# A change to a kernel

A Trainium2 kernel in raw Bass. Each change is traced through the code before it is run; then its result is given, and at the end why.

## The kernel

This version passes the check below. Parts that the changes do not touch are left out, as marked.

~~~python
import concourse.bass as bass
from concourse import mybir
from contextlib import ExitStack
def xattn_moe_kernel(
    nc: bass.Bass,
    x: bass.AP,
    ctx_kn: bass.AP,
    gate_kn: bass.AP,
    e_bias: bass.AP,
    w_gu: bass.AP,
    w_down: bass.AP,
# ... lines 12 to 18 stand in the diff
    ALU = mybir.AluOpType
    ACT = mybir.ActivationFunctionType
    X = mybir.AxisListType.X
    P = 128
    T, H = x.shape
    BATCH = ctx_kn.shape[0]
    E = gate_kn.shape[1]
    I = w_down.shape[1]
    GU = 2 * I
    C = T // P
    CPB = C // BATCH
    HC = C // 2
# ... lines 31 to 37 stand in the diff
    SW = [min(P, IS - a) for a in range(0, IS, P)]
    NS = len(SW)
    TH = T // 2
    assert E & (E - 1) == 0
    assert I0 <= P and I % 2 == 0
    MAX_SLOTS = (T * TOPK + E * (P - 1)) // P
    R = 4
    LAST = 4
    CL = C // LAST
    BLOCK = 8
    QUADS = -(-MAX_SLOTS // R)
    AHEAD = R + 2
    COLS = max(R * QUADS + AHEAD, R * (QUADS + 1) + 3)
# ... lines 51 to 53 left out
    with ctx:
        def sb(name, shape, dt=fp32):
            return ctx.enter_context(nc.sbuf_tensor(name, shape, dt))
        def sem(name):
            return ctx.enter_context(nc.semaphore(name))
        ident = sb("ident", [P, P])
        ident_bf = sb("ident_bf", [P, P], bf16)
        ones_bf = sb("ones_bf", [P, P], bf16)
        tri_bf = sb("tri_bf", [P, P], bf16)
        trie_bf = sb("trie_bf", [E, 2, E], bf16)
# ... lines 64 to 72 stand in the diff
        gate_sb = sb("gate_sb", [P, KB, E])
        bias_sb = sb("bias_sb", [P, E])
# ... lines 75 to 82 left out
        early = sb("early", [P, 3 * C * H])
# ... lines 84 to 107 left out
        x1 = sb("x1", [P, C, H])
        xf = sb("xf", [P, C, H])
        xfT = sb("xfT", [P, KB, T])
        scores = sb("scores", [P, C, E])
# ... lines 112 to 117 left out
        gmask = sb("gmask", [P, C * NGROUP])
        masked = sb("masked", [P, C, E])
# ... lines 120 to 126 stand in the diff
        ntl = sb("ntl", [E, 1])
        ntl_bf = sb("ntl_bf", [E, P], bf16)
        nh_bf = sb("nh_bf", [E, 2], bf16)
        has = sb("has", [E, 1])
        base = sb("base", [P, E])
        cum_col = sb("cum_col", [E, 2])
        pos = sb("pos", [P, C, E])
# ... lines 134 to 136 left out
        posj_h = sb("posj_h", [P, C, 8], fp16)
        posp_h = sb("posp_h", [P, C, 8], fp16)
# ... lines 139 to 148 stand in the diff
        quad_tab = sb("quad_tab", [1, QUADS + 1, 2, R], i32)
        used_tab = sb("used_tab", [1, E + 1], i32)
        first_tab = sb("first_tab", [1, E + 1], i32)
        sizes = sb("sizes", [1, 2], i32)
        quads_f = sb("quads_f", [1, 2])
        last_used = sb("last_used", [1, 1])
        s_silu = early[:, 3 * C * H - 2 * TH:3 * C * H].rearrange("p (b t) -> p b t", b=2)
# ... lines 156 to 168 stand in the diff
        gu_lo = sb("gu_lo", [P, 2, KB * GU], fp32r)
        silu = early_t[:, 0:2 * I].rearrange("p (b i) -> p b i", b=2)
# ... lines 171 to 177 stand in the diff
        ld_c, ld_gate, ld_bias, ld_sh = (sem(n) for n in ("ld_c", "ld_gate", "ld_bias", "ld_sh"))
        cqs_ok, dqq_ok, qs_ok, qv_ok, cq2_ok = (sem(n) for n in ("cqs_ok", "dqq_ok", "qs_ok", "qv_ok", "cq2_ok"))
        made = sem("made")
        dve = sem("dve")
        ln_var, ln_std = sem("ln_var"), sem("ln_std")
        camax_ok, camaxT_ok, cmx_v, cmx_ok, cbc_ok = (sem(n) for n in ("camax_ok", "camaxT_ok", "cmx_v", "cmx_ok", "cbc_ok"))
        cv_ok, cm_ok, cq_ok, t_ok, tx_ok = (sem(n) for n in ("cv_ok", "cm_ok", "cq_ok", "t_ok", "tx_ok"))
        xq_ok, xqT_ps, xqT_ok, att_ps, att_used = (sem(n) for n in ("xq_ok", "xqT_ps", "xqT_ok", "att_ps", "att_used"))
        xf_ok, xfT_ps, xfT_ok, logit_ps, score_ok = (sem(n) for n in ("xf_ok", "xfT_ps", "xfT_ok", "logit_ps", "score_ok"))
        mask_ok, cnt_ps, ntl_ok, cum_ps = (sem(n) for n in ("mask_ok", "cnt_ps", "ntl_ok", "cum_ps"))
        ohs_ok, ohj_ok, ohp_ok = (sem(n) for n in ("ohs_ok", "ohj_ok", "ohp_ok"))
        tab_ps, ge_ok, slot_ps, regs_ok, tabs_ok = (sem(n) for n in ("tab_ps", "ge_ok", "slot_ps", "regs_ok", "tabs_ok"))
        rows_st, cw_ok, zero_ok = sem("rows_st"), sem("cw_ok"), sem("zero_ok")
        sh_fin_v = sem("sh_fin_v")
        sh_gu, sh_act, sh_up, sh_int, sh_out, sh_outc, sh_fin = (
            sem(n) for n in ("sh_gu", "sh_act", "sh_up", "sh_int", "sh_out", "sh_outc", "sh_fin"))
# ... lines 194 to 209 stand in the diff
            return dram[0:T, 0:(cols or dram.shape[1])].rearrange("(c p) h -> p c h", p=P)
        ATT_BUFFER = [0, 1, 2, 0, 1, 0, 1, 0]
# ... lines 212 to 218 stand in the diff
                    with eng.Fori(first, first + BLOCK, 2) as pair:
# ... lines 220 to 226 stand in the diff
            eng.dma_start(d_ring[:, r, :, :], w_down[bass.ds(e, 1), :, :].rearrange("a (s p) h -> p (a s) h", p=I0)).then_inc(d_in[r], 16)
        def quads_of(eng):
            return eng.value_load(sizes[0:1, 0:1], min_val=1, max_val=QUADS)
        SLOT_ROWS = [(0, COLS), (COLS, COLS), (2 * COLS, E + 1), (2 * COLS + E + 1, E + 1)]
        SHARED = ["u0", "u1", "u2", "d0", "u3", "d1", "u4", "d2", "u5", "d3", "d4", "d5", "d6", "d7"]
        ONE_HOTS_AT = {"u3": [0], "d1": [1, 2], "u4": [3, 4], "d2": [5, 6], "u5": [7]}
        def gather(pool, r):
            pool.wait_ge(rows_st, 48)
            pool.sem_inc(pool_go, 1)
# ... lines 236 to 242 stand in the diff
        def vector_out(v, c):
            v.wait_ge(sh_out, c + 1)
            v.tensor_tensor(fin[:, c, :], OB[c % 2][:, 0:H], x1[:, c, :], ALU.add).then_inc(sh_fin_v, 1)
        def shared_out(act, c):
            act.wait_ge(sh_out, c + 1)
            if c >= 2:
                act.wait_ge(sh_fin, c - 1)
            act.activation(s_out[:, c % 2, :], OB[c % 2][:, 0:H], ACT.Copy).then_inc(sh_outc, 1)
        def rows_high(act, b):
            act.activation(r_hi[:, b, :, :], XT[b][:, 0:H].rearrange("p (k t) -> p k t", k=KB), ACT.Copy).then_inc(rhi_ok, 1)
        def number(eng, register):
            return eng.snap(register, min_val=0, max_val=E - 1)
        def four_registers(eng, name):
            return [eng.alloc_register(f"{name}{r}") for r in range(R)]
        def load_quad(eng, registers, quad, numbers_only=False):
            part = quad_tab[0:1, bass.ds(quad, 1), (1 if numbers_only else 0):2, :]
            eng.load(registers, part.rearrange("p q a r -> p (q a r)"))
        def weights_high(act, nth, b):
            act.activation(gu_hi[:, b:b + 1, :], gu_ring[:, bass.ds(nth % R, 1), :], ACT.Copy).then_inc(ghi_ok, 1)
        def weights_low(v, nth, b, count):
            v.wait_ge(ghi_ok, count)
            v.tensor_tensor(gu_lo[:, b:b + 1, :], gu_ring[:, bass.ds(nth % R, 1), :], gu_hi[:, b:b + 1, :].bitcast(fp32),
                            ALU.subtract).then_inc(glo_ok, 1)
        def rows_low(v, b, count):
# ... lines 267 to 274 stand in the diff
            v.tensor_tensor(inter[:, b, :], silu[:, b, :], GB[b][:, I:GU], ALU.mult).then_inc(inter_ok, 1)
        def shared_gate(act, u):
# ... lines 277 to 280 left out
            act.activation(s_silu[0:w, u % 2, :], bank[2 + 2 * (u % 2)][0:w, :], ACT.Silu).then_inc(sh_act, 1)
            act.activation(s_up[0:w, u % 2, :], bank[3 + 2 * (u % 2)][0:w, :], ACT.Copy).then_inc(sh_up, 1)
        @block.sync
        def _(sp):
            for h in range(2):
                sp.dma_start(x_sb[:, h * HC:(h + 1) * HC, :],
                             x[h * HC * P:(h + 1) * HC * P, :].rearrange("(c p) n -> p c n", p=P)).then_inc(ld_x[h], 16)
            sp.dma_start(c_sb[:, :, :], ctx_kn.rearrange("b (k p) n -> p (b k) n", p=P)).then_inc(ld_c, 16)
            sp.dma_start(gate_sb[:, :, :], gate_kn.rearrange("(k p) e -> p k e", p=P)).then_inc(ld_gate, 16)
            sp.dma_start(bias_sb[:, :], e_bias.partition_broadcast(P)).then_inc(ld_bias, 16)
            sp.dma_start(sgu_sb[:, :, :], ws_gu).then_inc(ld_sh, 16)
            full = IS // P * P
# ... lines 293 to 303 stand in the diff
            def first_slot(n):
                return sp.value_load(first_tab[0:1, bass.ds(n, 1)], min_val=1, max_val=MAX_SLOTS)
            def announce(loaded, place, loads, there):
                sp.wait_ge(loaded[place], loads * 16)
                sp.sem_inc(there, 1)
            experts = [used_expert(r) for r in range(3)]
            for r in range(3):
                load_gu(sp, experts[r], r)
            announce(gu_in, 0, 1, gu_there)
            experts.append(used_expert(3))
            load_down(sp, experts[0], 0)
            announce(gu_in, 1, 1, gu_there)
            load_gu(sp, experts[3], 3)
            load_down(sp, experts[1], 1)
            announce(gu_in, 2, 1, gu_there)
            announce(d_in, 0, 1, down_there)
            load_down(sp, experts[2], 2)
            announce(gu_in, 3, 1, gu_there)
# ... lines 322 to 329 stand in the diff
            sp.wait_ge(glo_ok, first)
            load_gu(sp, e, 0)
            with sp.Fori(0, E // R - 1) as i:
                with sp.If(i < rings):
                    e, first = used_expert(i * R + R), first_slot(i * R + 1)
                    for r in range(R):
                        e_next, first_next = used_expert(i * R + (R + r + 1)), first_slot(i * R + (r + 2))
                        sp.wait_ge(glo_ok, first_next)
                        load_gu(sp, e_next, (r + 1) % R)
                        announce(gu_in, r, i + 2, gu_there)
                        sp.wait_ge(out_ps, first)
                        load_down(sp, e, r)
                        announce(d_in, (r - 1) % R, i + (1 if r == 0 else 2), down_there)
# ... lines 343 to 348 stand in the diff
            def step(ins):
                steps[0] += 1
                ins.then_inc(made, 1)
            def cut(t, pattern, mult, op, fill):
                pool.affine_select(out=t, in_=t, compare_op=op, fill=fill, base=0, pattern=pattern,
                                   channel_multiplier=mult).then_inc(made, 1)
                steps[0] += 1
            step(pool.memset(ident[:, :], 0.0))
            step(pool.memset(ident_bf[:, :], 0.0))
            step(pool.memset(tri_bf[:, :], 1.0))
            step(pool.memset(trie_bf[:, :, :], 1.0))
# ... lines 360 to 366 stand in the diff
            cut(tri_bf[:, :], [[1, P]], -1, ALU.is_gt, 0.0)
            cut(trie_bf[:, :, :], [[-1, 2], [1, E]], -1, ALU.is_ge, 0.0)
            cut(tie[:, :, :], [[1, NGROUP], [-1, NGROUP]], 0, ALU.is_gt, 0.0)
            step(pool.iota(iota_row[:, :], pattern=[[1, COLS]], base=0, channel_multiplier=0,
# ... lines 371 to 384 stand in the diff
            pool.wait_ge(cq_ok, 1)
            pool.tensor_tensor(cq_flat[:, 0:HALF_C], cv[:, 0:HALF_C], cm[:, 0:HALF_C], ALU.subtract).then_inc(cq_ok, 1)
            for c in range(C):
                pool.wait_ge(t_ok, KB * (c + 1))
                pool.tensor_tensor(att[:, ATT_BUFFER[c], :], att[:, ATT_BUFFER[c], :], x_sb[:, c, :], ALU.add).then_inc(tx_ok, 1)
            for what in SHARED[:-HC]:
                n = int(what[1])
                if what[0] == "u":
# ... lines 393 to 395 left out
                    pool.tensor_tensor(s_int[0:w, n, :], s_silu[0:w, n % 2, :], s_up[0:w, n % 2, :], ALU.mult).then_inc(sh_int, 1)
                else:
                    add_chunk(pool, n)
# ... lines 399 to 432 stand in the diff
            act.activation(std[:, :], var_e[:, :], ACT.Sqrt).then_inc(ln_std, 1)
            act.wait_ge(cqs_ok, 1)
            act.wait_ge(ld_c, 16)
            for s in range(C * KB):
                a, n = s // KB, s % KB
                act.activation(cv[:, s * P:(s + 1) * P], c_sb[:, a, n * P:(n + 1) * P], ACT.Copy,
                               scale=cqs[:, s:s + 1]).then_inc(cv_ok, 1)
            act.wait_ge(qs_ok, 2)
            for s in range(C, C * KB):
                c, k = s // KB, s % KB
                act.activation(qv[:, s * P:(s + 1) * P], ln[:, c, k * P:(k + 1) * P], ACT.Copy,
                               scale=qs[:, s:s + 1]).then_inc(qv_ok, 1)
# ... lines 445 to 447 left out
            for h in range(2):
                act.wait_ge(xqT_ps, h + 1)
                act.activation(xqT[:, h * HC:(h + 1) * HC, :, :], bank[2 + h][:, :].bitcast(bf16).rearrange(
                    "p (c k t) -> p c k t", c=HC, k=KB), ACT.Copy).then_inc(xqT_ok, 1)
                act.wait_ge(dqq_ok, CPB)
                for c in range(h * HC, (h + 1) * HC):
# ... lines 454 to 457 left out
                    for n in range(KB):
                        act.activation(att[:, b, n * P:(n + 1) * P], bank[ATT_BANKS[b][0]][:, n * P:(n + 1) * P], ACT.Copy,
                                       scale=dqq[:, c, 0, n:n + 1]).then_inc(t_ok, 1)
                    if c == HC + 1:
                        second_root(0)
            for h in range(2):
                for b in range(h * HC // 2, (h + 1) * HC // 2):
                    act.wait_ge(xfT_ps, b + 1)
                    act.activation(xfT[:, :, 2 * b * P:(2 * b + 2) * P].rearrange("p k (c t) -> p c k t", t=P),
                                   bank[b % 2][:, :].rearrange("p (c k t) -> p c k t", c=2, k=KB), ACT.Copy).then_inc(xfT_ok, 1)
# ... lines 468 to 470 left out
                act.activation(scores[:, h * HC:(h + 1) * HC, :], bank[4 + h][:, 0:HC * E].rearrange(
                    "p (c e) -> p c e", c=HC), ACT.Sigmoid).then_inc(score_ok, 1)
            for what in SHARED[:-HC]:
                if what[0] == "u":
# ... lines 475 to 480 stand in the diff
                                   scale=token1[:, c:c + 1]).then_inc(ohj_ok, 1)
            act.wait_ge(regs_ok, 1)
            quads = quads_of(act)
# ... lines 484 to 486 left out
            for f in range(2):
                nth = number(act, first_nths[f])
# ... lines 489 to 494 left out
            act.activation(silu[:, 0, :], GB[0][:, 0:I], ACT.Silu).then_inc(silu_ok, 1)
# ... lines 496 to 502 stand in the diff
                                   ACT.Copy).then_inc(iT_ok, 1)
                    act.wait_ge(rT_ps, i * R + (r + 3))
                    rows_high(act, r % 2)
                    nth = number(act, nths[r])
                    if r == R - 1:
                        load_quad(act, nths, i + 1, numbers_only=True)
                    act.wait_ge(gu_there, (nth & (E - 1)) + 1)
# ... lines 510 to 518 stand in the diff
            made_by = [0]
            def step(ins):
                made_by[0] += 1
                ins.then_inc(dve, 1)
            def settle():
                v.wait_ge(dve, made_by[0])
            def norm_stats(src, c0, c1):
# ... lines 526 to 531 left out
                v.tensor_scalar(var_e[:, c0:c1], mv[:, c0:c1, 1], LN_EPS, None, ALU.add).then_inc(ln_var, 1)
# ... lines 533 to 551 left out
            def scales(src, floor, mul, div, to):
# ... lines 553 to 556 left out
                v.tensor_scalar(mul[:, :], mul[:, :], FP8_MAX, None, ALU.mult).then_inc(to, 1)
                v.tensor_scalar(div[:, :], div[:, :], 1.0 / FP8_MAX, None, ALU.mult).then_inc(to, 1)
# ... lines 559 to 566 left out
            v.tensor_scalar(var_e[:, :], mv[:, :, 1], LN_EPS, None, ALU.add).then_inc(ln_var, 1)
# ... lines 568 to 574 left out
            v.tensor_reduce(cmx[:, :], bank[0][0:16, 0:P], X, ALU.max).then_inc(cmx_v, 1)
            v.wait_ge(cmx_v, 1)
            v.tensor_scalar(cdiag[:, :], ident[0:16, 0:16], cmx[:, 0:1], None, ALU.mult).then_inc(cmx_ok, 1)
# ... lines 578 to 587 left out
            for h in range(CPB):
                v.tensor_tensor(
                    dqq[:, h::CPB, :, :], dq[:, :].rearrange("p (c k) -> p c k", k=KB)[:, h::CPB, :].unsqueeze(3)
                    .to_broadcast([P, BATCH, KB, KB]), cdq[:, :].rearrange("p (b k n) -> p b k n", b=BATCH, k=KB),
                    ALU.mult).then_inc(dqq_ok, 1)
# ... lines 593 to 613 left out
            def attend(c):
                v.wait_ge(att_ps, 2 * c + 2)
                v.wait_ge(tx_ok, c + 1)
                for n in range(KB):
                    cols = slice(n * P, (n + 1) * P)
                    ins = v.scalar_tensor_tensor(x1[:, c, cols], bank[ATT_BANKS[ATT_BUFFER[c]][1]][:, cols], dqq[:, c, 1, n:n + 1],
                                                 att[:, ATT_BUFFER[c], cols], ALU.mult, ALU.add)
                    if n == KB - 1:
                        ins.then_inc(att_used, 1)
# ... lines 623 to 631 left out
            for c in range(HC):
                normalise(xf, x1, c).then_inc(xf_ok, 1)
# ... lines 634 to 639 left out
            for c in range(HC, C):
                normalise(xf, x1, c).then_inc(xf_ok, 1)
            v.wait_ge(ld_bias, 16)
            for h in range(2):
# ... lines 644 to 666 left out
                step(v.tensor_tensor(masked[:, cs, :].rearrange("p c (g s) -> p (c g) s", s=GSZ),
                                     choice[:, cs, :].rearrange("p c (g s) -> p (c g) s", s=GSZ),
                                     gmask[:, gs].unsqueeze(2).to_broadcast([P, HC * NGROUP, GSZ]), ALU.mult))
# ... lines 670 to 674 left out
                    step(v.match_replace(replaced[:, c, :], top8[:, c, :], masked[:, c, :], -3.0e38))
# ... lines 676 to 682 stand in the diff
            step(v.tensor_scalar(ntl[:, :], cnt[:, :], ROUND, ROUND, ALU.add, ALU.subtract))
            settle()
            step(v.tensor_scalar(has[:, :], ntl[:, :], 1.0, None, ALU.min))
            step(v.tensor_copy(ntl_bf[:, :], ntl[:, 0:1].to_broadcast([E, P])))
            v.tensor_copy(nh_bf[:, 0:1], ntl[:, :]).then_inc(ntl_ok, 1)
# ... lines 688 to 694 stand in the diff
            step(v.reciprocal(winv[:, :], wsum[:, :]))
# ... lines 696 to 712 stand in the diff
                step(v.max(pos8[:, c, :], pos[:, c, :]))
            settle()
            step(v.tensor_scalar(posj[:, :, :], pos8[:, :, :], 1.0 / P, -1.0 / P - HALF, ALU.mult, ALU.add))
            settle()
            step(v.tensor_scalar(posj[:, :, :], posj[:, :, :], ROUND, ROUND, ALU.add, ALU.subtract))
            settle()
            step(v.tensor_copy(posj_h[:, :, :], posj[:, :, :]))
            step(v.tensor_scalar(posp[:, :, :], posj[:, :, :], -float(P), -1.0, ALU.mult, ALU.add))
# ... lines 721 to 723 left out
            def register_tables():
# ... lines 725 to 737 left out
                v.tensor_scalar(sizes[:, :], quads_f[:, :], ROUND, ROUND, ALU.add, ALU.subtract).then_inc(regs_ok, 1)
# ... lines 739 to 744 stand in the diff
                v.tensor_tensor(oh_p[:, c, :, :], posp_h[:, c, :].unsqueeze(1).to_broadcast([P, P, TOPK]),
                                iota_k[:, 0:P, :], ALU.is_equal).then_inc(ohp_ok, 1)
            quads = quads_of(v)
            experts, nths = four_registers(v, "v_expert"), four_registers(v, "v_nth")
            first_experts, first_nths = four_registers(v, "v_first_expert")[:2], four_registers(v, "v_first_nth")
            load_quad(v, experts + nths, 0)
# ... lines 751 to 757 stand in the diff
            for r in range(R):
                v.tensor_copy(gidx[:, r:r + 1], idx_tab[:, r:r + 1]).then_inc(gidx_ok, 1)
            for c in range(HC, C):
                vector_out(v, c)
                if c < HC + 2:
                    weights_low(v, number(v, first_nths[c - HC]), c - HC, c - HC + 1)
# ... lines 764 to 788 stand in the diff
            pe.wait_ge(camax_ok, 1)
            pe.transpose(bank[0][0:16, 0:P], camax[:, :], ident[:, :]).then_inc(camaxT_ok, 1)
            pe.wait_ge(cmx_ok, 1)
            pe.matmul(bank[1][:, 0:16], ones_f[0:16, :], cdiag[:, :], start=True, stop=True).then_inc(cbc_ok, 1)
            for h in range(2):
                pe.wait_ge(xq_ok, h + 1)
                to = bank[2 + h][:, :].bitcast(bf16).rearrange("p (c k t) -> p c k t", c=HC, k=KB)
                for c in range(HC):
                    for k in range(KB):
                        ins = pe.transpose(to[:, c, k, :], xq[:, h * HC + c, k * P:(k + 1) * P], ident_bf[:, :])
                ins.then_inc(xqT_ps, 1)
# ... lines 800 to 810 left out
            def turn_normalised(h):
                for c in range(h * HC, (h + 1) * HC):
                    pe.wait_ge(xf_ok, c + 1)
                    for k in range(KB):
                        at = ((c % 2) * KB + k) * P
                        ins = pe.transpose(bank[(c // 2) % 2][:, at:at + P], xf[:, c, k * P:(k + 1) * P], ident[:, :])
                    if c % 2:
                        ins.then_inc(xfT_ps, 1)
            def logits(h):
                pe.wait_ge(ld_gate, 16)
                for c in range(h * HC, (h + 1) * HC):
                    pe.wait_ge(xfT_ok, c // 2 + 1)
                    at = (c - h * HC) * E
                    for k in range(KB):
                        ins = pe.matmul(bank[4 + h][:, at:at + E], xfT[:, k, c * P:(c + 1) * P], gate_sb[:, k, :],
                                        start=(k == 0), stop=(k == KB - 1))
                ins.then_inc(logit_ps, 1)
            def shared_gate_up(u):
# ... lines 829 to 834 left out
                for which in range(2):
                    for k in range(KB):
                        at = which * IS + s * P
                        ins = pe.matmul(bank[2 + which + 2 * (u % 2)][0:SW[s], :], sgu_sb[:, k, at:at + SW[s]],
                                        xfT[:, k, h * TH:(h + 1) * TH], start=(k == 0), stop=(k == KB - 1))
                ins.then_inc(sh_gu, 1)
            def shared_down(c):
                h, at = c // HC, (c % HC) * P
                pe.wait_ge(sh_int, NS * (h + 1))
                if c >= HC + 2:
                    pe.wait_ge(sh_fin_v, c - HC - 1)
                elif c >= 2:
                    pe.wait_ge(sh_outc, c - 1)
                for s in range(NS):
                    ins = pe.matmul(OB[c % 2][:, 0:H], s_int[0:SW[s], h * NS + s, at:at + P], sd_sb[0:SW[s], s, :],
                                    start=(s == 0), stop=(s == NS - 1))
                ins.then_inc(sh_out, 1)
            def counts():
# ... lines 853 to 857 left out
                for c in range(C):
                    ins = pe.matmul(bank[1][0:E, 0:1], mask_bf[:, c, :], ones_bf[:, 0:1], start=(c == 0), stop=(c == C - 1))
                ins.then_inc(cnt_ps, 1)
            def cumulate():
                pe.wait_ge(ntl_ok, 2)
                pe.matmul(bank[1][:, 0:2 * E], ntl_bf[:, :], trie_bf[:, :, :].rearrange("p a e -> p (a e)"), start=True, stop=True)
                pe.matmul(bank[1][0:E, 2 * E:2 * E + 2], trie_bf[:, 0, :], nh_bf[:, :], start=True, stop=True).then_inc(cum_ps, 1)
            def slot_experts():
                pe.wait_ge(ge_ok, 2)
                rows_of = ((ones_f[0:E, 0:1], slot_ge), (has[:, 0:1], slot_ge), (ones_f[0:E, 0:1], used_ge), (ntl[:, 0:1], used_ge))
# ... lines 868 to 874 stand in the diff
                        pe.wait_ge(ohj_ok, c + 1)
                        pe.wait_ge(ohp_ok, c + 1)
                    ins = pe.matmul(bank[0][:, 0:COLS], oh_p[:, c, :, n % 8], oh_j[:, c, :, n % 8], start=(n == 0), stop=(n == C * 8 - 1))
                ins.then_inc(tab_ps, 1)
            turn_normalised(0)
            logits(0)
            pe.wait_ge(ld_sh, 48)
# ... lines 882 to 888 stand in the diff
                    routing()
            def turn_rows(r, b):
                for k in range(KB):
                    ins = pe.transpose(XT[b][:, k * P:(k + 1) * P], rows[:, r, k * P:(k + 1) * P], ident[:, :])
                ins.then_inc(rT_ps, 1)
            def gate_up(b):
                parts = [(gu, r, k) for k in range(KB) for gu, r in ((gu_hi, r_hi), (gu_lo, r_hi), (gu_hi, r_lo))]
                for s, (gu, r, k) in enumerate(parts):
                    ins = pe.matmul(GB[b][:, 0:GU], r[:, b, k, :], gu[:, b, k * GU:(k + 1) * GU],
                                    start=(s == 0), stop=(s == len(parts) - 1))
                ins.then_inc(gu_ps, 1)
            pe.wait_ge(tabs_ok, 1)
            for f in range(2):
                pe.wait_ge(row_in[f], 16)
# ... lines 903 to 905 left out
            gate_up(0)
# ... lines 907 to 913 stand in the diff
                    turn_rows((r + 2) % R, b)
                    pe.wait_ge(inter_ok, i * R + (r + 1))
                    for s in range(2):
                        ins = pe.transpose(IT[b][0:I0, s * P:(s + 1) * P], inter[:, b, s * I0:(s + 1) * I0], ident[:, :])
                    ins.then_inc(iT_ps, 1)
                    pe.wait_ge(glo_ok, i * R + (r + 2))
                    pe.wait_ge(rT_ok, i * R + (r + 2))
                    gate_up((r + 1) % 2)
                    nth = number(pe, nths[r])
                    place = bass.ds(nth % R, 1)
                    pe.wait_ge(down_there, (nth & (E - 1)) + 1)
                    if r == R - 1:
                        pe.load(nths, nth_tab[0:1, bass.ds(i * R + R, R)])
                    pe.wait_ge(iT_ok, i * R + (r + 1))
                    for s in range(2):
                        ins = pe.matmul(OB[b][:, 0:H], iT[:, b, s, :], d_ring[:, place, s, :], start=(s == 0), stop=(s == 1))
                    ins.then_inc(out_ps, 1)
            loop_over_quads(pe, quads, quad)
def kernel(x, ctx_2048, L0_ffn_gate_w, L0_ffn_e_bias, L0_ffn_gate_proj, L0_ffn_up_proj, L0_ffn_down_proj,
# ... lines 933 to 949 left out
    host = {
        "x": xs.reshape(t, h),
        "ctx_kn": arr(ctx_2048).transpose(0, 2, 1),
        "gate_kn": gate_w.T,
# ... lines 954 to 957 left out
        "ws_down": arr(L0_ffn_shared_down_w).T,
    }
    host = {k: np.ascontiguousarray(v) for k, v in host.items()}
# ... lines 961 to 969 stand in the diff
~~~

## The check

Each version is built for the chip and then run in the instruction-level simulator with its race detector on. The run must end, and the outputs must be finite and agree with the reference within bounds. A version can fail by a data race, a semaphore race, a deadlock, NaN or inf, wrong values, a read of memory that it has not written, or a refusal by the build. The simulator fills memory that was never written with NaN and refuses most reads of bytes that still belong to an earlier tile. The race detector takes semaphore waits and drains, with what follows from them, as order. Queue order serves between TensorE's matmuls and transposes, except in the row-tile case below; on another engine it does not order a compute instruction's write after an earlier compute instruction's read, whatever the distance. It also counts as data races, when nothing orders them, two engines on one PSUM bank and 32-partition quadrant, reads included; two matmuls from different row tiles of one tiling mode into one bank and quadrant; and two Pool instructions in which different Q7 cores both read or both write the same 16 partitions, the cores being counted from each operand's start partition. A wait on an engine's compute instruction covers its earlier compute instructions. Most reads of SBUF or PSUM bytes last written under another tensor's name are refused, padding included.

## Change 1, to the kernel above

~~~diff
--- before.py
+++ after.py
@@ -12,7 +12,7 @@
     ws_gu: bass.AP,
     ws_down: bass.AP,
     xfw: bass.AP,
-    acc: list,
+    planes: bass.AP,
     out: bass.AP,
 ):
     fp32, fp32r, bf16, fp16, i32 = mybir.dt.float32, mybir.dt.float32r, mybir.dt.bfloat16, mybir.dt.float16, mybir.dt.int32
@@ -31,7 +31,7 @@
     KB = H // P
     TOPK, NGROUP, TOPG = 8, 8, 4
     GSZ = E // NGROUP
-    ROW = H + E
+    ROW = H + 2 * E
     LN_EPS, FP8_MAX, ACT_EPS, W_EPS, SCALE = 1e-5, 448.0, 1e-4, 1e-6, 2.5
     I0 = I // 2
     IS = ws_down.shape[0]
@@ -64,9 +64,9 @@
         ones_f = sb("ones_f", [P, P])
         tie = sb("tie", [P, NGROUP, NGROUP])
         iota_row = sb("iota_row", [P, COLS])
-        part_pad = sb("part_pad", [P, 1])
         token1 = sb("token1", [P, C])
-        zeros = sb("zeros", [P, ROW])
+        pad_row = sb("pad_row", [P, R, ROW])
+        token8 = sb("token8", [P, C])
         xc = sb("xc", [P, C * H + BATCH * KB * H])
         x_sb = xc[:, 0:C * H].rearrange("p (c h) -> p c h", c=C)
         c_sb = xc[:, C * H:].rearrange("p (a n) -> p a n", n=H)
@@ -120,7 +120,9 @@
         top8 = sb("top8", [P, C, 8])
         replaced = sb("replaced", [P, C, E])
         mask_bf = sb("mask_bf", [P, C, E], bf16)
-        cw = sb("cw", [P, C, E])
+        cwd = sb("cwd", [P, C, 2, E])
+        cw, dest = cwd[:, :, 0, :], cwd[:, :, 1, :]
+        maskT = sb("maskT", [E, T], bf16)
         wsum = sb("wsum", [P, C])
         winv = sb("winv", [P, C])
         cnt = sb("cnt", [E, 1])
@@ -139,10 +141,12 @@
         iota_k = sb("iota_k", [P, COLS, TOPK], fp16)
         oh_p = xc[:, 0:C * P * TOPK // 2].bitcast(fp16).rearrange("p (c q k) -> p c q k", c=C, k=TOPK)
         oh_s = early[:, 0:C * 8 * COLS // 2].bitcast(fp16).rearrange("p (c j k) -> p c j k", c=C, k=TOPK)
-        oh_j = sb("oh_j", [P, C, COLS, TOPK], fp16)
+        oh_j_f = sb("oh_j_f", [P, C * COLS * TOPK // 2])
+        oh_j = oh_j_f[:, :].bitcast(fp16).rearrange("p (c j k) -> p c j k", c=C, k=TOPK)
         slot_ge = sb("slot_ge", [E, COLS])
         used_ge = sb("used_ge", [E, E + 1])
         padv = sb("padv", [P, COLS])
+        pad_at = sb("pad_at", [P, -(-COLS // R), R])
         idx_tab = sb("idx_tab", [P, COLS], i32)
         slot_tab = sb("slot_tab", [1, 2], i32)
         nth_tab = sb("nth_tab", [1, COLS], i32)
@@ -156,13 +160,13 @@
         s_up = early_q[:, :].rearrange("p (b t) -> p b t", b=2)
         s_int = sb("s_int", [P, 2 * NS, TH])
         s_out = sb("s_out", [P, 2, H])
-        fin = sb("fin", [P, C, H])
+        fin = x1
         gu_ring = early_c[:, 0:R * KB * GU].rearrange("p (r n) -> p r n", r=R)
         d_ring = sb("d_ring", [I0, R, 2, H])
         rows = sb("rows", [P, R, ROW])
-        wcol = sb("wcol", [P, R])
+        wcol = sb("wcol", [P, 2 * R])
         gidx = sb("gidx", [P, R], i32)
-        sidx = sb("sidx", [P, R], i32)
+        sidx = sb("sidx", [P, 2 * R], i32)
         r_hi = sb("r_hi", [P, 2, KB, P], fp32r)
         r_lo = sb("r_lo", [P, 2, KB, P], fp32r)
         gu_hi = sb("gu_hi", [P, 2, KB * GU], fp32r)
@@ -171,7 +175,10 @@
         inter = early_t[:, 2 * I:4 * I].rearrange("p (b i) -> p b i", b=2)
         iT = early_c[0:I0, R * KB * GU:R * KB * GU + 4 * P].rearrange("p (b s t) -> p b s t", b=2, s=2)
         y = early_cq[:, :].rearrange("p (r h) -> p r h", r=R)
-        y0, y1 = x_sb, c_sb
+        RANKS = TOPK * H
+        s_int_f = s_int[:, :, :].rearrange("p u t -> p (u t)")
+        homes = [(early, 3), (xc, 2), (oh_j_f, 2), (s_int_f, 1)]
+        back = [home[:, n * RANKS:(n + 1) * RANKS].rearrange("p (k h) -> p k h", k=TOPK) for home, count in homes for n in range(count)]
         bank = [ctx.enter_context(nc.psum_tensor(f"bank{b}", [P, 512], fp32)) for b in range(8)]
         XT, GB, IT, OB = bank[0:2], bank[2:4], bank[4:6], bank[6:8]
         ld_x = [sem(f"ld_x{h}") for h in range(2)]
@@ -194,16 +201,16 @@
         row_in = [sem(f"row_in{r}") for r in range(R)]
         gu_in = [sem(f"gu_in{r}") for r in range(R)]
         d_in = [sem(f"d_in{r}") for r in range(R)]
-        acc_in = [sem(f"acc_in{a}") for a in range(2)]
-        acc_half = sem("acc_half")
+        y_st = [sem(f"y_st{r}") for r in range(R)]
+        maskT_ps, maskT_ok, rank_ps, rank_free = (sem(n) for n in ("maskT_ps", "maskT_ok", "rank_ps", "rank_free"))
         pool_go = sem("pool_go")
         gu_there, down_there = sem("gu_there"), sem("down_there")
         wcol_ok = sem("wcol_ok")
-        gidx_ok, sidx_ok = sem("gidx_ok"), sem("sidx_ok")
+        gidx_ok = sem("gidx_ok")
         rhi_ok, ghi_ok, glo_ok = sem("rhi_ok"), sem("ghi_ok"), sem("glo_ok")
         rT_ps, rT_ok, gu_ps, silu_ok, inter_ok, iT_ps, iT_ok, out_ps, y_ok = (
             sem(n) for n in ("rT_ps", "rT_ok", "gu_ps", "silu_ok", "inter_ok", "iT_ps", "iT_ok", "out_ps", "y_ok"))
-        acc_ld = [sem(f"acc_ld{c}") for c in range(LAST)]
+        back_in = [sem(f"back_in{c}") for c in range(C)]
         y_sum, done = sem("y_sum"), sem("done")
         block = ctx.enter_context(nc.Block())
         def chunks(dram, cols=None):
@@ -212,7 +219,7 @@
         ATT_BANKS = [(4, 6), (5, 7), (0, 1)]
         ATT_AFTER = {c: max(d for d in range(c) if ATT_BUFFER[d] == ATT_BUFFER[c])
                      for c in range(C) if ATT_BUFFER[c] in ATT_BUFFER[:c]}
-        MADE = 17
+        MADE = 19
         def loop_over_quads(eng, quads, quad):
             with eng.Fori(0, QUADS, BLOCK) as first:
                 with eng.If(first < quads):
@@ -220,7 +227,7 @@
                         for n in range(2):
                             i = (pair + n).with_bounds(min_val=0, max_val=QUADS - 1)
                             with eng.If(i < quads):
-                                quad(i)
+                                quad(i, n)
         def load_gu(eng, e, r):
             eng.dma_start(gu_ring[:, r, :], w_gu[bass.ds(e, 1), :, :].rearrange("a p n -> (a p) n")).then_inc(gu_in[r], 16)
         def load_down(eng, e, r):
@@ -236,7 +243,7 @@
             pool.indirect_dma_start(
                 out=rows[:, r, :], out_offset=None, in_=xfw,
                 in_offset=bass.IndirectOffsetOnAxis(ap=gidx[:, r:r + 1], axis=0),
-                bounds_check=T + P - 1, oob_is_err=True).then_inc(row_in[r], 16)
+                bounds_check=T + R * P - 1, oob_is_err=True).then_inc(row_in[r], 16)
         def add_chunk(pool, c):
             pool.wait_ge(sh_outc, c + 1)
             pool.tensor_tensor(fin[:, c, :], s_out[:, c % 2, :], x1[:, c, :], ALU.add).then_inc(sh_fin, 1)
@@ -267,8 +274,9 @@
             v.wait_ge(rhi_ok, count)
             v.tensor_tensor(r_lo[:, b, :, :], XT[b][:, 0:H].rearrange("p (k t) -> p k t", k=KB), r_hi[:, b, :, :].bitcast(fp32),
                             ALU.subtract).then_inc(rT_ok, 1)
-        def copy_weight(v, e, r):
-            v.tensor_copy(wcol[:, r:r + 1], rows[:, r, bass.ds(e + H, 1)]).then_inc(wcol_ok, 1)
+        def copy_weight(v, e, r, place):
+            v.tensor_copy(sidx[:, place:place + 1], rows[:, r, bass.ds(e + (H + E), 1)])
+            v.tensor_copy(wcol[:, place:place + 1], rows[:, r, bass.ds(e + H, 1)]).then_inc(wcol_ok, 1)
         def combine(v, r, count):
             v.wait_ge(silu_ok, count)
             b = r % 2
@@ -293,11 +301,11 @@
             sp.dma_start(sd_sb[:, 0:IS // P, :], ws_down[0:full, :].rearrange("(s p) h -> p s h", p=P)).then_inc(ld_sh, 16)
             sp.dma_start(sd_sb[0:IS - full, IS // P, :], ws_down[full:IS, :]).then_inc(ld_sh, 16)
             sp.wait_ge(made, MADE)
-            sp.dma_start(xfw[T:T + P, :], zeros[:, :]).then_inc(rows_st, 16)
+            sp.dma_start(xfw[T:T + R * P, :].rearrange("(r p) n -> p r n", p=P), pad_row[:, :, :]).then_inc(rows_st, 16)
             sp.wait_ge(xf_ok, C)
             sp.dma_start(chunks(xfw, H), xf[:, :, :]).then_inc(rows_st, 16)
-            sp.wait_ge(cw_ok, 1)
-            sp.dma_start(xfw[0:T, H:ROW].rearrange("(c p) h -> p c h", p=P), cw[:, :, :]).then_inc(rows_st, 16)
+            sp.wait_ge(cw_ok, 2)
+            sp.dma_start(xfw[0:T, H:ROW].rearrange("(c p) h -> p c h", p=P), cwd[:, :, :, :].rearrange("p c a e -> p c (a e)")).then_inc(rows_st, 16)
             sp.wait_ge(regs_ok, 1)
             def used_expert(n):
                 return sp.value_load(used_tab[0:1, bass.ds(n, 1)], min_val=0, max_val=E - 1)
@@ -322,8 +330,6 @@
             announce(d_in, 1, 1, down_there)
             load_down(sp, experts[3], 3)
             announce(d_in, 2, 1, down_there)
-            sp.wait_ge(sh_fin, HC)
-            sp.dma_start(chunks(acc[0])[:, 0:HC, :], fin[:, 0:HC, :]).then_inc(acc_half, 16)
             e, first = used_expert(R), first_slot(1)
             rings = sp.value_load(sizes[0:1, 1:2], min_val=0, max_val=E // R - 1)
             quads = quads_of(sp)
@@ -343,6 +349,14 @@
                         e, first = e_next, first_next
             announce(gu_in, 0, rings + 2, gu_there)
             announce(d_in, R - 1, rings + 1, down_there)
+            for r in range(R):
+                sp.wait_ge(y_st[r], quads * 16 + 16)
+            for c in range(C):
+                sp.dma_start(back[c], planes[c * TOPK * P:(c + 1) * TOPK * P, :].rearrange("(p k) h -> p k h", k=TOPK)).then_inc(back_in[c], 16)
+            for c in range(C):
+                sp.wait_ge(y_sum, c + 1)
+                sp.dma_start(out[c * P:(c + 1) * P, :], fin[:, c, :]).then_inc(done, 16)
+            sp.wait_ge(done, 16 * C)
         @block.gpsimd
         def _(pool):
             steps = [0]
@@ -360,7 +374,7 @@
             step(pool.memset(tie[:, :, :], 1.0))
             step(pool.memset(ones_bf[:, :], 1.0))
             step(pool.memset(ones_f[:, :], 1.0))
-            step(pool.memset(zeros[:, :], 0.0))
+            step(pool.memset(pad_row[:, :, :], 0.0))
             pool.wait_ge(made, steps[0])
             cut(ident[:, :], [[-1, P]], 1, ALU.not_equal, 1.0)
             cut(ident_bf[:, :], [[-1, P]], 1, ALU.not_equal, 1.0)
@@ -371,14 +385,18 @@
                            allow_small_or_imprecise_dtypes=True))
             step(pool.iota(iota_k[:, :, :], pattern=[[1, COLS], [0, TOPK]], base=0, channel_multiplier=0,
                            allow_small_or_imprecise_dtypes=True))
-            step(pool.iota(part_pad[:, :], pattern=[[0, 1]], base=T + 1, channel_multiplier=1,
+            step(pool.iota(pad_at[:, :, :], pattern=[[0, -(-COLS // R)], [P, R]], base=T + 1, channel_multiplier=1,
                            allow_small_or_imprecise_dtypes=True))
             step(pool.iota(token1[:, :], pattern=[[P, C]], base=1, channel_multiplier=1,
                            allow_small_or_imprecise_dtypes=True))
+            step(pool.iota(token8[:, :], pattern=[[P * TOPK, C]], base=0, channel_multiplier=TOPK,
+                           allow_small_or_imprecise_dtypes=True))
+            step(pool.iota(pad_row[:, :, H + E:ROW], pattern=[[P, R], [0, E]], base=T * TOPK, channel_multiplier=1,
+                           allow_small_or_imprecise_dtypes=True))
             assert steps[0] == MADE
-            for a in range(2):
-                pool.dma_start(acc[a][T:T + P, :], zeros[:, 0:H]).then_inc(acc_in[a], 16)
-            pool.dma_start(chunks(acc[1]), zeros[:, 0:H].unsqueeze(1).to_broadcast([P, C, H])).then_inc(acc_in[1], 16)
+            pool.wait_ge(made, MADE)
+            for r in range(R):
+                pool.dma_start(planes[TOPK * T + r * P:TOPK * T + (r + 1) * P, :], pad_row[:, r, 0:H]).then_inc(y_st[r], 16)
             pool.wait_ge(cv_ok, C * KB)
             pool.wait_ge(cm_ok, 1)
             pool.tensor_tensor(cv[:, 0:HALF_C], cv[:, 0:HALF_C], cm[:, 0:HALF_C], ALU.add).then_inc(cq_ok, 1)
@@ -399,34 +417,24 @@
             for r in range(R):
                 pool.wait_ge(gidx_ok, r + 1)
                 gather(pool, r)
-            pool.wait_ge(sh_fin_v, HC)
-            pool.dma_start(chunks(acc[0])[:, HC:C, :], fin[:, HC:C, :]).then_inc(acc_in[0], 16)
-            pool.wait_ge(acc_half, 16)
             for f in range(2):
                 pool.wait_ge(gidx_ok, R + f + 1)
                 gather(pool, f)
             quads = quads_of(pool)
-            def quad(i):
+            def quad(i, odd):
                 for r in range(R):
                     pool.wait_ge(wcol_ok, i * R + (r + 3))
                     pool.wait_ge(gidx_ok, i * R + (r + AHEAD + 1))
                     gather(pool, (r + 2) % R)
-                    pool.wait_ge(sidx_ok, i * R + (r + 1))
                     pool.wait_ge(y_ok, i * R + (r + 1))
-                    pool.wait_ge(acc_in[r % 2], i * (16 * R // 2) + (32 + 16 * (r // 2)))
                     pool.sem_inc(pool_go, 1)
+                    place = odd * R + r
                     pool.indirect_dma_start(
-                        out=acc[r % 2], out_offset=bass.IndirectOffsetOnAxis(ap=sidx[:, r:r + 1], axis=0),
-                        in_=y[:, r, :], in_offset=None, bounds_check=T + P - 1, oob_is_err=True,
-                        compute_op=ALU.add).then_inc(acc_in[r % 2], 16)
+                        out=planes, out_offset=bass.IndirectOffsetOnAxis(ap=sidx[:, place:place + 1], axis=0),
+                        in_=y[:, r, :], in_offset=None, bounds_check=TOPK * T + R * P - 1, oob_is_err=True).then_inc(y_st[r], 16)
             loop_over_quads(pool, quads, quad)
             for r in range(R):
                 pool.wait_ge(row_in[r], quads * 16 + (32 if r < 2 else 16))
-            for a in range(2):
-                pool.wait_ge(acc_in[a], quads * (16 * R // 2) + 32)
-            pool.sem_inc(pool_go, 1)
-            pool.dma_start(acc[0][0:T, :], acc[1][0:T, :], accum_op=ALU.add, max_dma_last_dim=H * 4).then_inc(done, 16)
-            pool.wait_ge(done, 16)
         @block.scalar
         def _(act):
             act.wait_ge(ln_var, 1)
@@ -475,6 +483,10 @@
                     shared_gate(act, int(what[1]))
                 else:
                     shared_out(act, int(what[1]))
+                if what == "u3":
+                    for h in range(2):
+                        act.wait_ge(maskT_ps, h + 1)
+                        act.activation(maskT[:, h * TH:(h + 1) * TH], bank[0][0:E, 0:TH], ACT.Copy).then_inc(maskT_ok, 1)
                 for c in ONE_HOTS_AT.get(what, []):
                     act.wait_ge(ohs_ok, c + 1)
                     act.activation(oh_j[:, c, :, :], oh_s[:, c, :, :], ACT.Copy,
@@ -496,7 +508,7 @@
             nth = number(act, first_nths[2])
             act.wait_ge(gu_there, (nth & (E - 1)) + 1)
             weights_high(act, nth, 0)
-            def quad(i):
+            def quad(i, odd):
                 for r in range(R):
                     act.wait_ge(iT_ps, i * R + (r + 1))
                     act.activation(iT[:, r % 2, :, :], IT[r % 2][0:I0, 0:2 * P].rearrange("p (s t) -> p s t", s=2),
@@ -510,9 +522,10 @@
                     act.wait_ge(gu_ps, i * R + (r + 2))
                     act.activation(silu[:, (r + 1) % 2, :], GB[(r + 1) % 2][:, 0:I], ACT.Silu).then_inc(silu_ok, 1)
                     weights_high(act, nth, (r + 1) % 2)
-                    act.wait_ge(acc_in[r % 2], i * (16 * R // 2) + 16 * (r // 2 + 1))
+                    act.wait_ge(y_st[r], i * 16 + 16)
                     act.wait_ge(out_ps, i * R + (r + 1))
-                    act.activation(y[:, r, :], OB[r % 2][:, 0:H], ACT.Copy, scale=wcol[:, r:r + 1]).then_inc(y_ok, 1)
+                    place = odd * R + r
+                    act.activation(y[:, r, :], OB[r % 2][:, 0:H], ACT.Copy, scale=wcol[:, place:place + 1]).then_inc(y_ok, 1)
             loop_over_quads(act, quads, quad)
         @block.vector
         def _(v):
@@ -676,7 +689,7 @@
                 settle()
                 v.tensor_tensor(mask_bf[:, cs, :], replaced[:, cs, :], masked[:, cs, :], ALU.not_equal).then_inc(mask_ok, 1)
             v.wait_ge(mask_ok, 2)
-            step(v.tensor_tensor(cw[:, :, :], scores[:, :, :], mask_bf[:, :, :], ALU.mult))
+            step(v.tensor_tensor(cw, scores[:, :, :], mask_bf[:, :, :], ALU.mult))
             v.wait_ge(cnt_ps, 1)
             step(v.tensor_scalar(cnt[:, :], bank[1][0:E, 0:1], 1.0 / P, (P - 1.0) / P - HALF, ALU.mult, ALU.add))
             settle()
@@ -688,7 +701,7 @@
             settle()
             v.tensor_copy(nh_bf[:, 1:2], has[:, :]).then_inc(ntl_ok, 1)
             settle()
-            step(v.tensor_reduce(wsum[:, :], cw[:, :, :], X, ALU.add))
+            step(v.tensor_reduce(wsum[:, :], cw, X, ALU.add))
             settle()
             step(v.tensor_scalar(wsum[:, :], wsum[:, :], 1e-20, None, ALU.add))
             settle()
@@ -696,17 +709,18 @@
             settle()
             step(v.tensor_scalar(winv[:, :], winv[:, :], SCALE, None, ALU.mult))
             settle()
-            v.tensor_tensor(cw[:, :, :], cw[:, :, :], winv[:, :].unsqueeze(2).to_broadcast([P, C, E]), ALU.mult).then_inc(cw_ok, 1)
+            v.tensor_tensor(cw, cw, winv[:, :].unsqueeze(2).to_broadcast([P, C, E]), ALU.mult).then_inc(cw_ok, 1)
             v.wait_ge(cum_ps, 1)
             step(v.tensor_scalar(base[:, :], bank[1][:, E:2 * E], float(P), 1.0, ALU.mult, ALU.add))
             step(v.tensor_copy(cum_col[:, :], bank[1][0:E, 2 * E:2 * E + 2]))
             step(v.tensor_scalar(quads_f[:, 0:1], bank[1][0:1, E - 1:E], 1.0 / R, (R - 1.0) / R - 0.375, ALU.mult, ALU.add))
             settle()
-            step(v.tensor_tensor(pos[:, :, :], bank[0][:, :].rearrange("p (c e) -> p c e", c=C),
-                                 base[:, :].unsqueeze(1).to_broadcast([P, C, E]), ALU.add))
+            v.tensor_tensor(pos[:, :, :], bank[0][:, :].rearrange("p (c e) -> p c e", c=C),
+                            base[:, :].unsqueeze(1).to_broadcast([P, C, E]), ALU.add).then_inc(rank_free, 1)
             v.tensor_scalar(slot_ge[:, :], iota_row[0:E, :], cum_col[:, 0:1], None, ALU.is_ge).then_inc(ge_ok, 1)
             v.tensor_scalar(used_ge[:, :], iota_row[0:E, 0:E + 1], cum_col[:, 1:2], None, ALU.is_ge).then_inc(ge_ok, 1)
             settle()
+            v.wait_ge(rank_free, 1)
             step(v.tensor_tensor(pos[:, :, :], pos[:, :, :], mask_bf[:, :, :], ALU.mult))
             settle()
             for c in range(C):
@@ -739,6 +753,9 @@
                 v.wait_ge(regs_ok, 1)
             for c in range(C):
                 if c == HC:
+                    v.wait_ge(rank_ps, 1)
+                    v.tensor_tensor(dest, bank[0][:, :].rearrange("p (c e) -> p c e", c=C),
+                                    token8[:, :].unsqueeze(2).to_broadcast([P, C, E]), ALU.add).then_inc(cw_ok, 1)
                     register_tables()
                 v.tensor_tensor(oh_s[:, c, :, :], posj_h[:, c, :].unsqueeze(1).to_broadcast([P, COLS, TOPK]),
                                 iota_k[:, :, :], ALU.is_equal).then_inc(ohs_ok, 1)
@@ -751,7 +768,8 @@
             v.load(first_experts, slot_tab[0:1, :])
             v.load(first_nths, nth_tab[0:1, 0:R])
             v.wait_ge(tab_ps, 1)
-            step(v.tensor_scalar(padv[:, :], bank[0][:, 0:COLS], 0.0, part_pad[:, 0:1], ALU.is_equal, ALU.mult))
+            step(v.scalar_tensor_tensor(padv[:, :], bank[0][:, 0:COLS], 0.0,
+                                        pad_at[:, :, :].rearrange("p q r -> p (q r)")[:, 0:COLS], ALU.is_equal, ALU.mult))
             settle()
             v.scalar_tensor_tensor(idx_tab[:, :], bank[0][:, 0:COLS], -1.0, padv[:, :], ALU.add, ALU.add).then_inc(tabs_ok, 1)
             v.wait_ge(tabs_ok, 1)
@@ -764,25 +782,34 @@
             for f in range(2):
                 v.wait_ge(rT_ps, f + 1)
                 rows_low(v, f, f + 1)
-                copy_weight(v, number(v, first_experts[f]), f)
+                copy_weight(v, number(v, first_experts[f]), f, f)
                 v.tensor_copy(gidx[:, f:f + 1], idx_tab[:, R + f:R + f + 1]).then_inc(gidx_ok, 1)
             combine(v, 0, 1)
             weights_low(v, number(v, first_nths[2]), 0, 3)
-            def quad(i):
+            def quad(i, odd):
                 for r in range(R):
                     g = (r + 2) % R
                     v.wait_ge(rT_ps, i * R + (r + 3))
                     rows_low(v, r % 2, i * R + (r + 3))
-                    copy_weight(v, number(v, experts[r]), g)
+                    copy_weight(v, number(v, experts[r]), g, (odd * R + r + 2) % (2 * R))
                     combine(v, (r + 1) % R, i * R + (r + 2))
                     v.tensor_copy(gidx[:, g:g + 1], idx_tab[:, bass.ds(i * R + (r + AHEAD), 1)]).then_inc(gidx_ok, 1)
-                    v.wait_ge(acc_in[r % 2], i * (16 * R // 2) + 16 * (r // 2 + 1))
-                    v.tensor_copy(sidx[:, r:r + 1], idx_tab[:, bass.ds(i * R + r, 1)]).then_inc(sidx_ok, 1)
                     nth = number(v, nths[r])
                     if r == R - 1:
                         load_quad(v, experts + nths, i + 1)
                     weights_low(v, nth, (r + 1) % 2, i * R + (r + 4))
             loop_over_quads(v, quads, quad)
+            v.wait_ge(sh_fin, HC)
+            v.wait_ge(sh_fin_v, HC)
+            for c in range(C):
+                v.wait_ge(back_in[c], 16)
+                step(v.tensor_tensor(back[c][:, 0:4, :], back[c][:, 0:4, :], back[c][:, 4:8, :], ALU.add))
+                settle()
+                step(v.tensor_tensor(back[c][:, 0:2, :], back[c][:, 0:2, :], back[c][:, 2:4, :], ALU.add))
+                settle()
+                step(v.tensor_tensor(back[c][:, 0, :], back[c][:, 0, :], back[c][:, 1, :], ALU.add))
+                settle()
+                v.tensor_tensor(fin[:, c, :], fin[:, c, :], back[c][:, 0, :], ALU.add).then_inc(y_sum, 1)
         @block.tensor
         def _(pe):
             pe.wait_ge(made, MADE)
@@ -868,7 +895,21 @@
                 for (a, n), (weight, beyond) in zip(SLOT_ROWS, rows_of):
                     ins = pe.matmul(bank[1][0:1, a:a + n], weight, beyond[:, :], start=True, stop=True)
                 ins.then_inc(slot_ps, 1)
+            def ranks():
+                for h in range(2):
+                    if h == 0:
+                        pe.wait_ge(rank_free, 1)
+                    else:
+                        pe.wait_ge(maskT_ok, 1)
+                    for c in range(HC):
+                        ins = pe.matmul(bank[0][0:E, c * P:(c + 1) * P], mask_bf[:, h * HC + c, :], ident_bf[:, :], start=True, stop=True)
+                    ins.then_inc(maskT_ps, 1)
+                pe.wait_ge(maskT_ok, 2)
+                for c in range(C):
+                    ins = pe.matmul(bank[0][:, c * E:(c + 1) * E], maskT[:, c * P:(c + 1) * P], trie_bf[:, 1, :], start=True, stop=True)
+                ins.then_inc(rank_ps, 1)
             def places():
+                pe.wait_ge(cw_ok, 2)
                 for n in range(C * 8):
                     c = n // 8
                     if n % 8 == 0:
@@ -882,7 +923,7 @@
             shared_gate_up(0)
             turn_normalised(1)
             logits(1)
-            between = {"u2": [counts], "d0": [cumulate], "u3": [slot_experts], "d3": [places]}
+            between = {"u2": [counts], "d0": [cumulate], "u3": [slot_experts, ranks], "d3": [places]}
             for what in SHARED[1:]:
                 (shared_gate_up if what[0] == "u" else shared_down)(int(what[1]))
                 for routing in between.get(what, []):
@@ -907,7 +948,7 @@
             nths = four_registers(pe, "pe_nth")
             pe.load(nths, nth_tab[0:1, 0:R])
             quads = quads_of(pe)
-            def quad(i):
+            def quad(i, odd):
                 for r in range(R):
                     b = r % 2
                     pe.wait_ge(row_in[(r + 2) % R], i * 16 + (16 if r + 2 < R else 32))
@@ -961,9 +1002,9 @@
     nc = bacc.Bacc("TRN2", target_bir_lowering=False, num_devices=1)
     fp32 = mybir.dt.float32
     ins = [nc.dram_tensor(k, v.shape, mybir.dt.from_np(v.dtype), kind="ExternalInput").ap() for k, v in host.items()]
-    xfw = nc.dram_tensor("xfw", (t + 128, h + e), fp32).ap()
-    out = nc.dram_tensor("out", (t + 128, h), fp32, kind="ExternalOutput").ap()
-    acc = [out, nc.dram_tensor("acc1", (t + 128, h), fp32).ap()]
-    xattn_moe_kernel(nc, *ins, xfw, acc, out)
+    xfw = nc.dram_tensor("xfw", (t + 512, h + 2 * e), fp32).ap()
+    planes = nc.dram_tensor("planes", (8 * t + 512, h), fp32).ap()
+    out = nc.dram_tensor("out", (t, h), fp32, kind="ExternalOutput").ap()
+    xattn_moe_kernel(nc, *ins, xfw, planes, out)
     r = run_bass_kernel_spmd(nc, [host], core_ids=[0])
-    return r.results[0]["out"][:t].reshape(b, s, h)
+    return r.results[0]["out"].reshape(b, s, h)
~~~

### Trace

1. Hunks in order.
- `acc` becomes `planes`, and `ROW` becomes `H + 2*E`.
- `pad_row` replaces `zeros`; `token8`, `maskT`, `pad_at` and `cwd` (holding `cw` and `dest`) are new.
- `oh_j` becomes a view of `oh_j_f`; `fin` becomes `x1`; `wcol` and `sidx` double to 2R.
- `back` takes views of `early`, `xc`, `oh_j_f` and `s_int`.
- `acc_in`, `acc_half` and `sidx_ok` go; `y_st`, `maskT_*`, `rank_*` and `back_in` arrive. `MADE` is 19, and `quad` takes a parity.
- `copy_weight` also fills `sidx`. SP gains the tail. Pool scatters without accumulate. ACT evacuates `maskT`. Vector writes `dest` and sums `back`. PE gains `ranks` on bank 0. The host shapes change.

2. Sizes. `bank[0]` viewed as `(c e)` with C=8 gives E=64. The two-chunk transpose in one bank gives KB=2, H=256, T=1024. The slices of `c_sb` with `a = s // KB` up to 7 give BATCH=4. MAX_SLOTS = (8192+8128)/128 = 127, QUADS=32, COLS=max(134,135)=135.
RANKS=2048 fp32. `early` has 6144, which is 3 views. `xc` has 2048+2048, which is 2 views. `oh_j_f` has 8\*135\*4=4320, at least 4096. `s_int_f` has 2\*3\*512=3072, at least 2048 (u0..u5 give NS=3). Eight views all fit.

3. Space. `pad_row` for `zeros` adds 6144-1280=4864 bytes. `cwd` adds 2048, `maskT` 2048, `rows` 1024, and the small ones about 600. `fin` frees 8192. The net is about 2.4 KB per partition. The total cannot be formed, because many allocations are left out.

4. MADE. `pad_at` replaces `part_pad` one for one; `token8` and the `pad_row` iota add two, so 17+2=19. Does the iota race with the memset of `pad_row`? `pool.wait_ge(made, steps[0])` stands after the memsets, so it does not. The Pool DMAs from `pad_row` follow `pool.wait_ge(made, MADE)`, and the SP copy has the same wait.

5. Rank arithmetic. `mask_bf[:, c, :]` is [128,64] as lhsT; times identity it gives [64,128], and four of these fill 512 columns. `trie_bf[:, 1, :]` keeps e-1-k>=0, a strict prefix, so the product counts chosen experts below e: 0 to 7 for the chosen ones. `token8` is 1024c+8p. The reload `(p k) h` from row 1024c reads 1024c+8p+k, the same rows. All 8192 rows are written if each token has eight experts, as the eight-way `match_replace` gives.

6. Bank 0. Vector reads `pos` out of it and increments `rank_free`; PE waits for that. ACT reads half 0 after `maskT_ps` 1, and PE writes half 1 after `maskT_ok` 1. PE writes ranks after `maskT_ok` 2. Vector reads `dest` after `rank_ps` 1. `places` writes after `cw_ok` 2, and the second `cw_ok` increment is the `dest` instruction. No two engines overlap on the bank. Each rank or transpose matmul is a single `start=True` group, so clearing the written-bits harms no open sum, as the Trainium skill's PSUM page describes. All row tiles start at partition 0.

7. Is there a cycle at u3? PE runs `shared_gate_up(3)`, then waits on `ge_ok` and `rank_free`, both set by Vector before any one-hot. ACT finishes `shared_gate(3)`, then serves `maskT` before waiting on `ohs_ok`. Vector makes `ohs` 0..3, then waits `rank_ps`, which needs only PE and ACT. ACT needs `ohs_ok` 5 at u4, after `rank_ps`. No cycle.
`pos` lost its `step`, but `v.wait_ge(rank_free, 1)` precedes its rewrite.

8. `sidx` ring. Let n=4i+r. Vector writes item n+2 into place (n+2)%8; items 0 and 1 go to places 0 and 1. `pair` is even, so `odd` is the parity of i. At i=0, r=3 the place is 5; at i=1, r=2 it is (4+2+2)%8=0, for item 8.
Has the scatter of item 0 landed by then? Vector in iteration 6 waits `rhi_ok` 9, which ACT gives in iteration 6, after iteration 4 waited `y_st[0]` >= 32, the completion of scatter 0. Generally the old occupant n-6 was confirmed by ACT in iteration n-2.
Pool reads place n%8 after `wcol_ok` n+3, where n+1 suffices. The increment on the `wcol` copy covers the earlier `sidx` copy.

9. Is `y_st` a mixed count? `y_st[r]` gets 16 from the pad DMA, then 16 per quad. The first scatter waits `y_ok`, which ACT gives only after `y_st[r]` >= 16. Scatter n follows completion of n-4 the same way. No wait can be met by a mixture. ACT's `y[:, r, :]` overwrite is covered by the same wait.

10. Do scatters in flight collide in `planes`? Up to four may be in flight. Real tokens have unique rows. The pad index for slot s is T+128(s%4)+p, at most 1535, inside T+R\*P-1. Its row holds 8192+128(s%4)+p, at most 8703, the bound. Slots s and s+4 share pad rows but are ordered by step 9. Exact addresses are disjoint. A detector that took a scatter as touching all of `planes` would object; nothing printed says it does.

11. Pad index operand: `scalar_tensor_tensor` has one PSUM input, `bank[0]`, and one SBUF input, `pad_at`, 135 of 136 columns. It is legal. The extra gathers at the end are pads or used rows, with `e` within 0..63.

12. Removed waits. Pool no longer waits `sh_fin_v` or `acc_half`; these only guarded the stores from `fin`. Gathers 4 and 5 still wait `gidx_ok`, set after `copy_weight` for those rows.

13. `fin = x1`. `add_chunk` and `vector_out` work in place. `normalise` read x1 before `xf_ok`, which leads through PE to `sh_out`. The final Vector sums wait `sh_fin` and `sh_fin_v` at 4.

14. Tail. SP waits all four `y_st` at quads\*16+16. That implies the last `y_ok`, then the last `out_ps`, so PE reads of `s_int`, `oh_p` and `oh_j` are past; ACT's reads of `oh_s` and `c_sb` precede its last `y_ok`. The Pool reads of `s_silu` and `x_sb` were passed on by `sh_int` and `tx_ok`.
Do these share bytes with `early`? Their definitions are left out. `gu_ring` cannot fit in what `oh_s` and `s_silu` leave of `early`, and no printed line makes them alias.
`back_in[c]` guards each sum, `settle()` separates the in-place halvings, and `y_sum` guards each output DMA.

15. Weighing. No fault follows from the printed lines. The riskiest access is the unaccumulated scatter into `planes` with four in flight, closed by the distinct pad rows and `act.wait_ge(y_st[r], i * 16 + 16)`. The remaining doubts are the hidden aliases and the unseen space total. The forecast is a pass.

Verdict before the run: it passes the check (chance of passing: 77 in 100).

### Result

The version passed the check. It also gave the right result on a Trainium2 chip.

## Why change 1 passed

A near version failed with a data race:

~~~text
RaceCondition: Single-core race (core 0)
WRITE(planes) without proper synchronization with prior op WRITE(planes) that updates y_st0 to 64, but this WRITE only waited on y_st0 >= 48. Both are SDMA packets (numbered per (queue, engine) ring, over the whole run, in the order their producers registered them): prior is packet #27 on SWDGE queue 0 (qPoolDynamic) engine 0; current is packet #29 on SWDGE queue 0 (qPoolDynamic) engine 0: same ring (engine 0), but no packet from #27 up to (not including) #29 carries DMB or WB, and a bit on the later packet itself orders nothing before it. Remedy: DMB or WB on the earlier packet (or one betwee [cut]
[cut]
~~~

From that version to this one (the hunks that bear on the fault; one other is left out):

~~~diff
--- before.py
+++ after.py
@@ -65,7 +65,6 @@
         tie = sb("tie", [P, NGROUP, NGROUP])
         iota_row = sb("iota_row", [P, COLS])
-        part_pad = sb("part_pad", [P, 1])
         token1 = sb("token1", [P, C])
-        pad_row = sb("pad_row", [P, ROW])
+        pad_row = sb("pad_row", [P, R, ROW])
         token8 = sb("token8", [P, C])
         xc = sb("xc", [P, C * H + BATCH * KB * H])
@@ -148,4 +147,5 @@
         used_ge = sb("used_ge", [E, E + 1])
         padv = sb("padv", [P, COLS])
+        pad_at = sb("pad_at", [P, -(-COLS // R), R])
         idx_tab = sb("idx_tab", [P, COLS], i32)
         slot_tab = sb("slot_tab", [1, 2], i32)
@@ -244,5 +244,5 @@
                 out=rows[:, r, :], out_offset=None, in_=xfw,
                 in_offset=bass.IndirectOffsetOnAxis(ap=gidx[:, r:r + 1], axis=0),
-                bounds_check=T + P - 1, oob_is_err=True).then_inc(row_in[r], 16)
+                bounds_check=T + R * P - 1, oob_is_err=True).then_inc(row_in[r], 16)
         def add_chunk(pool, c):
             pool.wait_ge(sh_outc, c + 1)
@@ -302,5 +302,5 @@
             sp.dma_start(sd_sb[0:IS - full, IS // P, :], ws_down[full:IS, :]).then_inc(ld_sh, 16)
             sp.wait_ge(made, MADE)
-            sp.dma_start(xfw[T:T + P, :], pad_row[:, :]).then_inc(rows_st, 16)
+            sp.dma_start(xfw[T:T + R * P, :].rearrange("(r p) n -> p r n", p=P), pad_row[:, :, :]).then_inc(rows_st, 16)
             sp.wait_ge(xf_ok, C)
             sp.dma_start(chunks(xfw, H), xf[:, :, :]).then_inc(rows_st, 16)
@@ -386,5 +386,5 @@
             step(pool.iota(iota_k[:, :, :], pattern=[[1, COLS], [0, TOPK]], base=0, channel_multiplier=0,
                            allow_small_or_imprecise_dtypes=True))
-            step(pool.iota(part_pad[:, :], pattern=[[0, 1]], base=T + 1, channel_multiplier=1,
+            step(pool.iota(pad_at[:, :, :], pattern=[[0, -(-COLS // R)], [P, R]], base=T + 1, channel_multiplier=1,
                            allow_small_or_imprecise_dtypes=True))
             step(pool.iota(token1[:, :], pattern=[[P, C]], base=1, channel_multiplier=1,
@@ -392,11 +392,10 @@
             step(pool.iota(token8[:, :], pattern=[[P * TOPK, C]], base=0, channel_multiplier=TOPK,
                            allow_small_or_imprecise_dtypes=True))
-            step(pool.iota(pad_row[:, H + E:ROW], pattern=[[0, E]], base=T * TOPK, channel_multiplier=1,
+            step(pool.iota(pad_row[:, :, H + E:ROW], pattern=[[P, R], [0, E]], base=T * TOPK, channel_multiplier=1,
                            allow_small_or_imprecise_dtypes=True))
             assert steps[0] == MADE
             pool.wait_ge(made, MADE)
             for r in range(R):
-                ps = slice(r * P // R, (r + 1) * P // R)
-                pool.dma_start(planes[TOPK * T:TOPK * T + P, :][ps, :], pad_row[ps, 0:H]).then_inc(y_st[r], 16)
+                pool.dma_start(planes[TOPK * T + r * P:TOPK * T + (r + 1) * P, :], pad_row[:, r, 0:H]).then_inc(y_st[r], 16)
             pool.wait_ge(cv_ok, C * KB)
             pool.wait_ge(cm_ok, 1)
@@ -433,5 +432,5 @@
                     pool.indirect_dma_start(
                         out=planes, out_offset=bass.IndirectOffsetOnAxis(ap=sidx[:, place:place + 1], axis=0),
-                        in_=y[:, r, :], in_offset=None, bounds_check=TOPK * T + P - 1, oob_is_err=True).then_inc(y_st[r], 16)
+                        in_=y[:, r, :], in_offset=None, bounds_check=TOPK * T + R * P - 1, oob_is_err=True).then_inc(y_st[r], 16)
             loop_over_quads(pool, quads, quad)
             for r in range(R):
@@ -770,5 +769,6 @@
             v.load(first_nths, nth_tab[0:1, 0:R])
             v.wait_ge(tab_ps, 1)
-            step(v.tensor_scalar(padv[:, :], bank[0][:, 0:COLS], 0.0, part_pad[:, 0:1], ALU.is_equal, ALU.mult))
+            step(v.scalar_tensor_tensor(padv[:, :], bank[0][:, 0:COLS], 0.0,
+                                        pad_at[:, :, :].rearrange("p q r -> p (q r)")[:, 0:COLS], ALU.is_equal, ALU.mult))
             settle()
             v.scalar_tensor_tensor(idx_tab[:, :], bank[0][:, 0:COLS], -1.0, padv[:, :], ALU.add, ALU.add).then_inc(tabs_ok, 1)
@@ -1003,6 +1003,6 @@
     fp32 = mybir.dt.float32
     ins = [nc.dram_tensor(k, v.shape, mybir.dt.from_np(v.dtype), kind="ExternalInput").ap() for k, v in host.items()]
-    xfw = nc.dram_tensor("xfw", (t + 128, h + 2 * e), fp32).ap()
-    planes = nc.dram_tensor("planes", (8 * t + 128, h), fp32).ap()
+    xfw = nc.dram_tensor("xfw", (t + 512, h + 2 * e), fp32).ap()
+    planes = nc.dram_tensor("planes", (8 * t + 512, h), fp32).ap()
     out = nc.dram_tensor("out", (t, h), fp32, kind="ExternalOutput").ap()
     xattn_moe_kernel(nc, *ins, xfw, planes, out)
~~~

Every padding entry of a slot is scattered into `planes`, and up to four scatters are in flight. The only order for a scatter of ring place r is `act.wait_ge(y_st[r], i * 16 + 16)`, which covers the scatter four slots earlier. Two neighbouring slots must therefore not name the same row. Token rows are unique by token and rank. Padding rows are kept apart by `pad_at`: entry p of slot s gathers row T+128(s%4)+p. There the `pad_row` iota with `[[P, R], [0, E]]` holds 8192+128(s%4)+p.

The near version used `part_pad` and `[[0, E]]`, so a padding entry in partition p of any slot went to row 8192+p. Its message fits. `y_st0` reaches 64 with the pad DMA and three scatters, so the prior write is slot 8. The current write had only `y_st0 >= 48` behind it, which is ACT's wait before making y for slot 8. The current write is likely slot 9, with padding in the same partition.

In the passing version only slots a multiple of four apart share padding rows, and that wait orders them. The message says that sharing a ring does not order the two writes here, because no packet from #27 up to #29 carries DMB or WB. The Trainium skill's DMA page says that queue order is not completion order, and that the ordering a kernel author has is the completion semaphore.

The trace in hindsight. Step 10 decided it, resting on step 9: four scatters in flight, padding rows distinct by s%4, and s against s+4 ordered by `y_st[r]`. No step of it fails. The recount gives the same 135 columns, eight views, padding destinations up to 8703, and a net growth of 2396 bytes.

Step 3 could not form the space total, and step 14 rested on left-out definitions of `early_t` and `early_c`. Its "`gu_ring` cannot fit" also needs GU, which is not printed. The pass settles for the check that the space suffices and that those aliases do no harm. It also settles step 10's doubt whether a scatter counts as touching all of `planes`. The chip run gave the right result.

To carry over. When a scatter-add chained by waits becomes plain scatters with several in flight, check the padding entries as well as the real ones: each destination row shared by two slots needs the earlier scatter's completion semaphore, or rows of its own per ring place.
